# A change to a kernel

A Trainium2 kernel in raw Bass. Each change is traced through the code before it is run; then its result is given, and at the end why.

## The inputs

The reference program's inputs, by name, type and shape:

~~~text
x: float32 [64, 64, 256]
cond_8: float32 [64, 8]
L0_cond_W_base: float32 [256, 256]
L0_cond_b_base: float32 [256]
L0_cond_As: float32 [8, 16, 256]
L0_cond_Bs: float32 [8, 256, 16]
L0_ffn_gate_w: float32 [8, 256]
L0_ffn_w_gate: float32 [8, 256, 352]
L0_ffn_w_up: float32 [8, 256, 352]
L0_ffn_w_down: float32 [8, 352, 256]
L0_ffn_sw_gate: float32 [256, 704]
L0_ffn_sw_up: float32 [256, 704]
L0_ffn_sw_down: float32 [704, 256]
~~~

## The kernel

This version passes the check below. Parts that the changes do not touch are left out, as marked.

~~~python
from contextlib import ExitStack
import concourse.bass as bass
from concourse import mybir
F32 = mybir.dt.float32
F32R = mybir.dt.float32r
BF16 = mybir.dt.bfloat16
I32 = mybir.dt.int32
U32 = mybir.dt.uint32
ALU = mybir.AluOpType
ACT = mybir.ActivationFunctionType
AX = mybir.AxisListType
P = 128
TOPK = 2
LORA_SCALING = 2.0
ROUTED_SCALE = 2.5
def adaln_moe(nc, x, cond, w_base, b_base, lora_a, lora_b, gate_w, w_gate, w_up, w_down,
              sw_gate, sw_up, sw_down, out):
    NB, SEQ, D = x.shape
    E, RANK, _ = lora_a.shape
    F = w_gate.shape[2]
    T = NB * SEQ
    NT = T // P
    K = D // P
    ER = E * RANK
    NS = sw_gate.shape[1] // F
    NE = E + NS
    FULL = F // P
    REST = F - FULL * P
    FC = FULL + 1
    NBLK = (TOPK * T + E * (P - 1)) // P
    NBLKP = NBLK + NBLK % 2
    DX = D + E
    HOT0 = 5
    HOT1 = HOT0 + NT // 4
    NPRE = HOT1 + 1
    FIN_A = 3 * NPRE - NT + 2
    RANK_AT = 3
    MATH = ((0, 0, 0, 4), (0, 0, 4, 3), (4, 3, 4, 3))
    assert NPRE % 2 == 0 and FIN_A % 2 == 0 and FIN_A >= 2 and NPRE > FIN_A
    assert SEQ * 2 == P and K == 2 and ER == P and NS == 2 and E == 8 and REST > 0
    x_rows = x.rearrange("b s d -> (b s) d")
    out_rows = out.rearrange("b s d -> (b s) d")
    x1_dram = nc.dram_tensor("x1_rows", (T, D), F32, kind="Internal").ap()
    y_dram = nc.dram_tensor("y_slots", (NBLK * P, D), F32, kind="Internal").ap()
    base_dram = nc.dram_tensor("base_rows", (NPRE * P, D), F32, kind="Internal").ap()
    with ExitStack() as ctx:
        def sb(name, shape, dt=F32, where=ctx):
            return where.enter_context(nc.sbuf_tensor(name, shape, dt))
        def sem(name):
            return ctx.enter_context(nc.semaphore(name))
        bank = [ctx.enter_context(nc.psum_tensor(f"bank{i}", [P, 512], F32)) for i in range(8)]
        gu_h = sb("gu_h", [P, NE, K, 2 * F], F32R)
        dn_h = sb("dn_h", [P, NE, FC, D], F32R)
        with ExitStack() as own:
            gu_own = sb("gu_own", [P, NE, K, 2 * F], F32, own)
            dn_own = sb("dn_own", [P, NE, FC, D], F32, own)
        gu_l = sb("gu_l", [P, NE, K, 2 * F], F32R)
        dn_l = sb("dn_l", [P, NE, FC, D], F32R)
        ident = sb("ident", [P, P])
        spare = sb("spare", [1, 4])
        logits = sb("logits", [P, NT, E])
        top_w = [sb(f"top_w{c}", [P, NT]) for c in range(TOPK)]
# ... lines 63 to 67 left out
        rt_h = sb("rt_h", [P, D], F32R)
        rt_l = sb("rt_l", [P, D], F32R)
        act = sb("act", [P, F])
        g = sb("g", [P, FC * P])
        down_e = sb("down_e", [P, E])
        tri = sb("tri", [P, P], BF16)
        ones = sb("ones", [P, P], BF16)
        step128 = sb("step128", [P, NT])
        upto = sb("upto", [P, E, E])
        iota_row = sb("iota_row", [P, P])
        iota_blk = sb("iota_blk", [P, NBLKP])
        tok_id = sb("tok_id", [P, NT])
        mark = sb("mark", [P, NT + 1, E], BF16)
        with ExitStack() as proj:
            wa_h = sb("wa_h", [P, K, DX + ER], F32R, proj)
            wa_l = sb("wa_l", [P, K, DX + ER], F32R, proj)
            b_h = sb("b_h", [P, DX], F32R, proj)
            b_l = sb("b_l", [P, DX], F32R, proj)
            bias = sb("bias", [P, DX], F32, proj)
            w_tok = sb("w_tok", [P, NT, E], F32, proj)
            xin = [sb(f"xin{i}", [P, D], F32, proj) for i in range(4)]
            hw = sb("hw", [P, ER], F32, proj)
            hw_h = sb("hw_h", [P, P], F32R, proj)
            hw_l = sb("hw_l", [P, P], F32R, proj)
            with ExitStack() as raw:
                base_raw = sb("base_raw", [P, K, D], F32, raw)
                a_raw = sb("a_raw", [P, D], F32, raw)
# ... lines 95 to 101 left out
        with ExitStack() as ffn:
            gt_h = sb("gt_h", [P, FC * P], F32R, ffn)
            gt_l = sb("gt_l", [P, FC * P], F32R, ffn)
            y_sb = [sb(f"y_sb{i}", [P, D], F32, ffn) for i in range(2)]
            res = [sb(f"res{i}", [P, D], F32, ffn) for i in range(2)]
            with ExitStack() as route:
                R3 = [P, NT, E]
                with ExitStack() as math:
                    prob = sb("prob", R3, F32, math)
                    prob2 = sb("prob2", R3, F32, math)
                    pos = sb("pos", R3, F32, math)
                    tmp = sb("tmp", R3, BF16, math)
                    hot = [sb(f"hot{c}", R3, BF16, math) for c in range(TOPK)]
                    over = sb("over", [P, E, NT], BF16, math)
                row_hot = [[sb(f"row_hot{c}_{i}", [P, P], F32R, route) for i in range(4)] for c in range(TOPK)]
                blk_hot = [[sb(f"blk_hot{c}_{i}", [P, NBLKP], F32R, route) for i in range(4)] for c in range(TOPK)]
                red = sb("red", [P, NT], F32, route)
                top_v = [sb(f"top_v{c}", [P, NT], F32, route) for c in range(TOPK)]
                ee = sb("ee", [P, E, E], F32, route)
                nb = sb("nb", [P, E], F32, route)
                bend = sb("bend", [P, E], F32, route)
                bbase = sb("bbase", [P, E], F32, route)
                slot_f = sb("slot_f", [P, TOPK, NT], F32, route)
                part_i = sb("part_i", [P, TOPK, NT], I32, route)
                blk_of = sb("blk_of", [P, TOPK, NT], F32, route)
                row_of = sb("row_of", [P, TOPK, NT], F32, route)
                blk_cmp = sb("blk_cmp", [1, NBLKP, E], BF16, route)
                blk_ef = sb("blk_ef", [1, NBLKP], F32, route)
                pack_f = sb("pack_f", [1, NBLKP], F32, route)
            idx = [sb(f"idx{i}", [P, 1], I32, ffn) for i in range(2)]
            pick = [[sb(f"pick{c}_{i}", [P, D], F32, ffn) for i in range(2)] for c in range(TOPK)]
            pidx = [[sb(f"pidx{c}_{i}", [P, 1], I32, ffn) for i in range(2)] for c in range(TOPK)]
            e_res = [sb(f"e_res{i}", [P, D], F32, ffn) for i in range(2)]
            e_pick = [[sb(f"e_pick{c}_{i}", [P, D], F32, ffn) for i in range(2)] for c in range(TOPK)]
            e_pidx = [[sb(f"e_pidx{c}_{i}", [P, 1], I32, ffn) for i in range(2)] for c in range(TOPK)]
        s_ident = sem("s_ident")
        s_const = sem("s_const")
        s_cw = sem("s_cw")
        s_cx = sem("s_cx")
        s_cwt, s_gate, s_cwf = sem("s_cwt"), sem("s_gate"), sem("s_cwf")
        s_cwh, s_cwl = sem("s_cwh"), sem("s_cwl")
        s_raw = [sem(f"s_raw{u}") for u in range(2)]
        s_raw_end = [sem(f"s_raw_end{u}") for u in range(2)]
        s_whi, s_wlo = sem("s_whi"), sem("s_wlo")
        s_pool = sem("s_pool")
        s_xin = [sem(f"s_xin{i}") for i in range(4)]
        s_tx, s_txh, s_txl = sem("s_tx"), sem("s_txh"), sem("s_txl")
        s_main, s_hw, s_thw = sem("s_main"), sem("s_hw"), sem("s_thw")
        s_hwh, s_hwl = sem("s_hwh"), sem("s_hwl")
        s_p, s_x1, s_lg = sem("s_p"), sem("s_x1"), sem("s_lg")
        s_x1st = [sem(f"s_x1st{i}") for i in range(2)]
        s_r, s_exp, s_exp_in, s_gz = sem("s_r"), sem("s_exp"), sem("s_exp_in"), sem("s_gz")
        s_mark, s_rank = sem("s_mark"), sem("s_rank")
        s_hot = sem("s_hot")
        s_perm, s_routed, s_blk = sem("s_perm"), sem("s_routed"), sem("s_blk")
        def ffn_sems(tag):
            names = "row rt rth rtl G U act g gT gTh gTl D y".split()
            return {n: [sem(f"{tag}_{n}{i}") for i in range(2)] if n == "row" else sem(f"{tag}_{n}")
                    for n in names}
        fp, fe, fs = ffn_sems("pre"), ffn_sems("ex"), ffn_sems("post")
        s_yst = [sem(f"s_yst{i}") for i in range(2)]
        s_idx = sem("s_idx")
        s_bres = [sem(f"s_bres{i}") for i in range(2)]
        s_bout = [sem(f"s_bout{i}") for i in range(2)]
        s_res = [sem(f"s_res{i}") for i in range(2)]
# ... lines 167 to 172 left out
        TX, MAIN, THW = bank[0], bank[1:5], bank[5]
        XB, GB, UB, TB, YB, RANK_B, PERM_B = bank[0], bank[1], bank[2], bank[3], bank[4], bank[6], bank[7]
        def known(i, below):
            return isinstance(i, int) and i < below
        def three_pass(pe, o, lh, ll, rh, rl, start, stop, skip=False):
            pe.matmul(o, lh, rh, start=start, stop=False, skip_group_check=skip)
            pe.matmul(o, lh, rl, start=False, stop=False, skip_group_check=skip)
            return pe.matmul(o, ll, rh, start=False, stop=stop, skip_group_check=skip)
        def turns(eng, lo, hi, step, n=2, after=None):
            count = (hi - lo) // n
            if count:
                with eng.Fori(0, count) as j:
                    for u in range(n):
                        step(j * n + (lo + u), (lo + u) % n)
                        if after:
                            after(j, u)
            for i in range(lo + n * count, hi):
                step(i, i % n)
        def with_early(eng, step):
            def one(m, par):
                step(m, par, (m, par), None if known(m, 1) else (m - 1, 1 - par))
# ... lines 194 to 201 left out
        def half_of(i, par):
            return i // 2 if isinstance(i, int) else (i - par % 2) // 2
        def quarter_of(i, par):
            return i // 4 if isinstance(i, int) else (i - par) // 4
        def weight_parts(e):
            for k in range(K):
                yield tuple(w[:, bass.ds(e, 1), k, :].rearrange("p e f -> p (e f)") for w in (gu_own, gu_h, gu_l))
            yield tuple(w[:, bass.ds(e, 1), 0:FULL, :].rearrange("p e c d -> p (e c d)") for w in (dn_own, dn_h, dn_l))
            yield tuple(w[0:REST, bass.ds(e, 1), FULL, :].rearrange("p e d -> p (e d)") for w in (dn_own, dn_h, dn_l))
        def hots(v, t, buf):
            if not known(t, 4):
                v.wait_ge(s_perm, t - 3)
            for c in range(TOPK):
                v.tensor_scalar(row_hot[c][buf][:], iota_row[:], row_of[:, c, bass.ds(t, 1)], None, ALU.is_equal)
                ins = v.tensor_scalar(blk_hot[c][buf][:], iota_blk[:], blk_of[:, c, bass.ds(t, 1)],
                                      tok_id[:, bass.ds(t, 1)], ALU.is_equal, ALU.mult)
            ins.then_inc(s_hot, 1)
        @block.sync
        def _(sp):
            sp.dma_start(g_raw[:], gate_w).then_inc(s_cw, 16)
            sp.dma_start(base_raw[:], w_base.rearrange("(k p) c -> p k c", p=P)).then_inc(s_cw, 16)
            sp.dma_start(a_raw[:], lora_a.rearrange("e r c -> (e r) c")).then_inc(s_cw, 16)
            for k in range(K):
                sp.dma_start(b_raw[:, k, :].rearrange("p (e r) -> p e r", e=E),
                             lora_b[:, k * P:(k + 1) * P, :].rearrange("e o r -> o e r")).then_inc(s_cw, 16)
            for k in range(K):
                sp.dma_start(b_col[:, k:k + 1], b_base[k * P:(k + 1) * P].rearrange("(p a) -> p a", a=1)
                             ).then_inc(s_cw, 16)
            def load_rows(s, t, par, first):
                if not known(t, first + 2):
                    sp.wait_ge(s["rt"], t - (first + 1))
                sp.dma_start(rows[par][:], x1_dram[bass.ds(t * P, P), :]).then_inc(s["row"][par], 16)
            def load_x(t, par):
                if not known(t, 4):
                    sp.wait_ge(s_tx, t - 3)
                sp.dma_start(xin[par][:], x_rows[bass.ds(t * P, P), :]).then_inc(s_xin[par], 16)
            def store_x1(t, buf):
                sp.wait_ge(s_x1, t + 2)
                sp.dma_start(x1_dram[bass.ds(t * P, 2 * P), :].rearrange("(t p) d -> p t d", p=P),
                             x1[buf][:]).then_inc(s_x1st[buf], 16)
            def landed(n, u):
                if known(n, NE) and n == NE - 1:
                    return s_raw_end[u]
                if not known(n, 1):
                    sp.wait_ge(s_whi, n * 4 - (3 if u == 0 else 1))
                return s_raw[u]
            def load_gu(n):
                done = landed(n, 0)
                for w, sw, c in ((w_gate, sw_gate, 0), (w_up, sw_up, F)):
                    src = (sw[:, n * F:(n + 1) * F].rearrange("(k p) f -> p k f", p=P) if known(n, NS) else
                           w[bass.ds(n - NS, 1)].rearrange("e (k p) f -> p (e k) f", p=P))
                    sp.dma_start(gu_own[:, bass.ds(n, 1), :, c:c + F].rearrange("p e k f -> p (e k) f"),
                                 src).then_inc(done, 16)
            def load_dn(n):
                done = landed(n, 1)
                src = (sw_down[n * F:(n + 1) * F, :] if known(n, NS) else
                       w_down[bass.ds(n - NS, 1)].rearrange("e f d -> (e f) d"))
                sp.dma_start(dn_own[:, bass.ds(n, 1), 0:FULL, :].rearrange("p e c d -> p (e c) d"),
                             src[0:FULL * P, :].rearrange("(c p) d -> p c d", p=P)).then_inc(done, 16)
                sp.dma_start(dn_own[0:REST, bass.ds(n, 1), FULL, :].rearrange("p e d -> p (e d)"),
                             src[FULL * P:F, :]).then_inc(done, 16)
            def four(n):
                for u in range(4):
                    if not (isinstance(n, int) and 4 * n + u + 5 >= NT):
                        load_x(n * 4 + (u + 5), (u + 1) % 4)
                    if u % 2 == 0 and not known(n, 1):
                        store_x1(n * 4 + (u - 4), u // 2)
                    if u == 1:
                        load_gu(n + 1)
                    if u == 2:
                        load_dn(n + 1)
            load_x(0, 0)
            sp.dma_start(bias[:, 0:D], b_base.rearrange("(a o) -> a o", a=1).broadcast_to([P, D])).then_inc(s_cx, 16)
            for h in range(2):
                sp.dma_start(w_tok[h * SEQ:(h + 1) * SEQ, :, :],
# ... lines 277 to 288 left out
            four(NT // 4 - 2)
            sp.wait_ge(s_x1st[0], 16)
            for t in range(2):
                load_rows(fp, t, t, 0)
            four(NT // 4 - 1)
            def load_res(t, par, done):
                sp.dma_start(res[par][:], x_rows[bass.ds(t * P, P), :]).then_inc(done[par], 16)
            def store_base(t, par):
                sp.wait_ge(fp["y"], t + 1)
                sp.dma_start(base_dram[bass.ds(t * P, P), :], y_sb[par][:]).then_inc(s_bout[par], 16)
# ... lines 299 to 302 left out
            for p in range(2):
                sp.wait_ge(s_x1st[p], 16 * (NT // 4))
            for t in range(2):
                load_res(t, t, s_bres)
            def step_p(t, par):
                load_rows(fp, t, par, 0)
                store_base(t - 2, par)
                load_res(t, par, s_bres)
# ... lines 311 to 313 left out
            def store_y(i, par):
                sp.wait_ge(fe["y"], i + 1)
                sp.dma_start(y_dram[bass.ds(i * P, P), :], y_sb[par][:]).then_inc(s_yst[par], 16)
            turns(sp, 0, NBLK - 2, store_y)
            def store_out(u, par, ready):
                sp.wait_ge(*ready)
                sp.dma_start(out_rows[bass.ds((u + NPRE) * P, P), :], y_sb[par][:]).then_inc(s_out[par], 16)
            def store_early(q, par):
                sp.wait_ge(s_emix, q * 2 + 2)
                sp.dma_start(out_rows[bass.ds(q * P, P), :], e_res[par][:]).then_inc(s_eout[par], 16)
            def load_base(q, par):
                if not known(q, 2):
                    sp.wait_ge(s_eout[par], half_of(q, par) * 16)
                sp.dma_start(e_res[par][:], base_dram[bass.ds(q * P, P), :]).then_inc(s_eres[par], 16)
# ... lines 328 to 355 left out
        def _(pool):
            n_pool = [0]
            def link(ins):
                n_pool[0] += 1
                ins.then_inc(s_pool, 1)
                pool.wait_ge(s_pool, n_pool[0])
            def before_dma():
                pool.tensor_tensor(spare[0:1, 1:2], spare[0:1, 0:1], spare[0:1, 0:1], ALU.add)
            link(pool.memset(spare[:], 0.0))
            link(pool.memset(ident[:], 1.0))
            pool.affine_select(out=ident[:], in_=ident[:], compare_op=ALU.is_equal, fill=0.0, base=0,
                               pattern=[[-1, P]], channel_multiplier=1).then_inc(s_ident, 1)
            small = dict(allow_small_or_imprecise_dtypes=True)
            pool.memset(g[:, F:], 0.0).then_inc(s_gz, 1)
            pool.iota(down_e[:], pattern=[[-1, E]], base=E, channel_multiplier=0, **small)
            pool.iota(step128[:], pattern=[[P, NT]], base=0, channel_multiplier=0, **small)
            pool.iota(iota_row[:], pattern=[[1, P]], base=0, channel_multiplier=0, **small)
            pool.iota(iota_blk[:], pattern=[[1, NBLKP]], base=0, channel_multiplier=0, **small)
            pool.iota(tok_id[:], pattern=[[P, NT]], base=0, channel_multiplier=1, **small)
            pool.memset(ones[:], 1.0)
            link(pool.memset(tri[:], 1.0))
            link(pool.affine_select(out=tri[:], in_=tri[:], compare_op=ALU.is_gt, fill=0.0, base=0,
                                    pattern=[[1, P]], channel_multiplier=-1))
            link(pool.memset(upto[:], 1.0))
            link(pool.affine_select(out=upto[:], in_=upto[:], compare_op=ALU.is_ge, fill=0.0, base=0,
                                    pattern=[[1, E], [-1, E]], channel_multiplier=0))
            pool.memset(mark[:, NT, :], 0.0).then_inc(s_const, 1)
            def low_parts(n):
                for part, (own_ap, hi, lo) in enumerate(weight_parts(n)):
                    pool.wait_ge(s_whi, n * 4 + part + 1)
                    pool.tensor_tensor(lo, own_ap, hi.bitcast(F32), ALU.subtract).then_inc(s_wlo, 1)
            for n in range(NS):
                low_parts(n)
            with pool.Fori(NS, NE) as n:
                low_parts(n)
            pool.wait_ge(s_routed, 1)
            pool.wait_ge(fp["rt"], NPRE)
            def gather(i, par):
                if not known(i, 2):
                    pool.wait_ge(fe["rt"], i - 1)
                pool.tensor_copy(idx[par][:], perm_i[:, bass.ds(i, 1)]).then_inc(s_idx, 1)
                pool.wait_ge(s_idx, i + 1)
                before_dma()
                pool.indirect_dma_start(rows[par][:], None, x1_dram,
                                        bass.IndirectOffsetOnAxis(ap=idx[par][:, 0:1], axis=0)
                                        ).then_inc(fe["row"][par], 16)
            gather(0, 0)
            gather(1, 1)
# ... lines 404 to 406 left out
            def gather_y(t, count, to, to_idx, counted, landed):
                for c in range(TOPK):
                    pool.tensor_copy(to_idx[c][:], slot_i[:, c, bass.ds(t, 1)]).then_inc(counted, 1)
                    pool.wait_ge(counted, count + (c + 1))
                    before_dma()
                    pool.indirect_dma_start(to[c][:], None, y_dram,
                                            bass.IndirectOffsetOnAxis(ap=to_idx[c][:, 0:1], axis=0)
                                            ).then_inc(landed, 16)
            def gather_late(t, par):
                if not known(t, NPRE + 2):
                    pool.wait_ge(s_mix, (t - (NPRE + 1)) * 2)
                gather_y(t, (t - NPRE) * 2, [pick[c][par] for c in range(TOPK)],
                         [pidx[c][par] for c in range(TOPK)], s_pidx, s_pick[par])
            def gather_early(q, par):
                if not known(q, 2):
                    pool.wait_ge(s_emix, q * 2 - 2)
                gather_y(q, q * 2, [pick[par] for pick in e_pick], [pi[par] for pi in e_pidx], s_epidx, s_epick[par])
            def step_y(m, par, q, _):
                if q:
                    gather_early(*q)
                gather_late(m + (NPRE + 2), par)
# ... lines 428 to 430 left out
        def pe_turn_g(pe, s, i):
            pe.wait_ge(s["g"], i + 1)
            for c in range(FC):
                mm = pe.transpose(TB[:, c * P:(c + 1) * P], g[:, c * P:(c + 1) * P], ident[:])
            mm.then_inc(s["gT"], 1)
        def pe_gate_up(pe, s, e, rows_ready):
            pe.wait_ge(s["rtl"], rows_ready)
            for b, c, name in ((GB, 0, "G"), (UB, F, "U")):
                for k in range(K):
                    wh = gu_h[:, bass.ds(e, 1), k, c:c + F].rearrange("p e f -> p (e f)")
                    wl = gu_l[:, bass.ds(e, 1), k, c:c + F].rearrange("p e f -> p (e f)")
                    mm = three_pass(pe, b[:, 0:F], rt_h[:, k * P:(k + 1) * P], rt_l[:, k * P:(k + 1) * P],
                                    wh, wl, k == 0, k == K - 1)
                mm.then_inc(s[name], 1)
        def pe_turn_rows(pe, s, i, par):
            pe.wait_ge(s["row"][par], half_of(i, par) * 16 + 16)
            for k in range(K):
                mm = pe.transpose(XB[:, k * P:(k + 1) * P], rows[par][:, k * P:(k + 1) * P], ident[:])
            mm.then_inc(s["rt"], 1)
        def pe_down(pe, s, i, e, start, stop, between=None):
            pe.wait_ge(s["gTl"], i + 1)
            for c in range(FC):
# ... lines 453 to 457 left out
                mm = three_pass(pe, YB[:, 0:D], gt_h[0:n, c * P:(c + 1) * P], gt_l[0:n, c * P:(c + 1) * P],
                                wh, wl, start and c == 0, stop and c == FC - 1)
            mm.then_inc(s["D"], 1)
        def act_gt(sc, s, i):
            sc.wait_ge(s["gT"], i + 1)
            sc.copy(gt_h[:], TB[:, 0:FC * P]).then_inc(s["gTh"], 1)
        def act_silu(sc, s, i):
            sc.wait_ge(s["G"], i + 1)
            if not known(i, 1):
                sc.wait_ge(s["g"], i)
            sc.activation(act[:], GB[:, 0:F], ACT.Silu).then_inc(s["act"], 1)
        def act_rows(sc, s, i):
            sc.wait_ge(s["rt"], i + 1)
            sc.copy(rt_h[:], XB[:, 0:D]).then_inc(s["rth"], 1)
        def dve_gt(v, s, i):
            v.wait_ge(s["gTh"], i + 1)
            v.tensor_tensor(gt_l[:], TB[:, 0:FC * P], gt_h[:].bitcast(F32), ALU.subtract).then_inc(s["gTl"], 1)
        def dve_g(v, s, i):
            v.wait_ge(s["act"], i + 1)
            v.wait_ge(s["U"], i + 1)
            if not known(i, 1):
                v.wait_ge(s["gT"], i)
            v.tensor_tensor(g[:, 0:F], UB[:, 0:F], act[:], ALU.mult).then_inc(s["g"], 1)
        def dve_rows(v, s, i):
            v.wait_ge(s["rth"], i + 1)
            v.tensor_tensor(rt_l[:], XB[:, 0:D], rt_h[:].bitcast(F32), ALU.subtract).then_inc(s["rtl"], 1)
        def pe_shared(pe, s, u, par, last=False, early=None, late=None, before=None):
            if not known(u, 1):
                pe_turn_g(pe, s, u * 2 - 1)
# ... lines 487 to 501 left out
            if not known(u, 1):
                pe.wait_ge(s["y"], u)
            pe_down(pe, s, u * 2, 0, True, False)
        def pe_shared_end(pe, s, n):
            pe_turn_g(pe, s, 2 * n - 1)
            pe_down(pe, s, 2 * n - 1, 1, False, True)
        def act_shared(sc, s, u, last=False, mid=None, end=None, before=None):
            if not known(u, 1):
                act_gt(sc, s, u * 2 - 1)
# ... lines 511 to 514 left out
                before[1]()
            if mid:
                mid()
            act_gt(sc, s, u * 2)
            act_silu(sc, s, u * 2 + 1)
            if not last:
                act_rows(sc, s, u + 1)
            if end:
                end()
        @block.tensor
        def _(pe):
            pe.wait_ge(s_ident, 1)
            pe.wait_ge(s_cw, 16 * 7)
            for k in range(K):
                mm = pe.transpose(bank[3][:, k * E:(k + 1) * E], g_raw[:, k * P:(k + 1) * P], ident[0:E, 0:E])
            mm.then_inc(s_cwt, 1)
            for k in range(K):
                for o in range(K):
                    pe.transpose(bank[k][:, o * P:(o + 1) * P], base_raw[:, o, k * P:(k + 1) * P], ident[:])
                pe.transpose(bank[k][:, DX:DX + ER], a_raw[:, k * P:(k + 1) * P], ident[:])
                pe.transpose(bank[2][:, k * P:(k + 1) * P], b_raw[:, k, :], ident[:])
            pe.wait_ge(s_gate, 1)
            for k in range(K):
                for o in range(K):
                    pe.matmul(bank[k][:, D:DX], base_raw[:, o, k * P:(k + 1) * P], gate_t[:, o, :],
                              start=(o == 0), stop=(o == K - 1))
            for o in range(K):
                pe.matmul(bank[2][:, D:DX], b_raw[:, o, :], gate_t[:, o, :], start=(o == 0), stop=(o == K - 1))
            for o in range(K):
                mm = pe.matmul(bank[4][:, 0:E], b_col[:, o:o + 1].broadcast_to([P, P]), gate_t[:, o, :],
                               start=(o == 0), stop=(o == K - 1))
            mm.then_inc(s_cwf, 1)
            def turn_x(i, par):
                pe.wait_ge(s_xin[par], quarter_of(i, par) * 16 + 16)
                for k in range(K):
                    mm = pe.transpose(TX[:, k * P:(k + 1) * P], xin[par][:, k * P:(k + 1) * P], ident[:])
                mm.then_inc(s_tx, 1)
            def main(i, par, k):
                if k == 0 and not known(i, 4):
                    pe.wait_ge(s_lg, i - 3)
                mm = three_pass(pe, MAIN[par][:, 0:DX + ER], xt_h[par % 2][:, k * P:(k + 1) * P],
                                xt_l[par % 2][:, k * P:(k + 1) * P], wa_h[:, k, :], wa_l[:, k, :],
                                k == 0, k == K - 1)
                if k == K - 1:
                    mm.then_inc(s_main, 1)
            def turn_hw(i):
                pe.wait_ge(s_hw, i + 1)
                pe.transpose(THW[:, 0:P], hw[:], ident[:]).then_inc(s_thw, 1)
            def lora_out(i, par):
                pe.wait_ge(s_hwl, i + 1)
                three_pass(pe, MAIN[par][:, 0:DX], hw_h[:], hw_l[:], b_h[:], b_l[:], False, True,
                           skip=True).then_inc(s_p, 1)
            def step(i, par):
                pe.wait_ge(s_txl, i + 1)
                if not (isinstance(i, int) and i + 1 >= NT):
                    turn_x(i + 1, (par + 1) % 4)
                main(i, par, 0)
# ... lines 572 to 578 left out
            pe.wait_ge(s_cwh, K + 1)
            pe.wait_ge(s_cwl, K + 1)
            for i in range(4):
                step(i, i)
            turns(pe, 4, NT - 1, step, 4)
            step(NT - 1, (NT - 1) % 4)
            lora_out(NT - 2, (NT - 2) % 4)
            turn_hw(NT - 1)
            pe_turn_rows(pe, fp, 0, 0)
            lora_out(NT - 1, (NT - 1) % 4)
            def rank():
                pe.wait_ge(s_const, 1)
                pe.wait_ge(s_mark, 1)
                W = (NT + 1) * E
                pe.matmul(RANK_B[:, 0:W], tri[:], mark[:].rearrange("p t e -> p (t e)"), start=True, stop=True)
                for t in range(NT):
                    src = mark[:, t:t + 1, :].broadcast_to([P, NT - t, E])
                    mm = pe.matmul(RANK_B[:, (t + 1) * E:W], ones[:], src, start=False, stop=(t == NT - 1),
                                   skip_group_check=True)
                mm.then_inc(s_rank, 1)
            def perm(t, buf):
                pe.wait_ge(s_hot, t + 1)
                for c in range(TOPK):
                    mm = pe.matmul(PERM_B[:, 0:NBLKP], row_hot[c][buf][:], blk_hot[c][buf][:],
                                   start=isinstance(t, int) and t == 0 and c == 0,
                                   stop=isinstance(t, int) and t == NT - 1 and c == TOPK - 1)
                mm.then_inc(s_perm, 1)
            def perm_a(u):
                perm((u - HOT0) * 4, 0)
                perm((u - HOT0) * 4 + 1, 1)
            def perm_b(u):
                perm((u - HOT0) * 4 + 2, 2)
                perm((u - HOT0) * 4 + 3, 3)
            pe.wait_ge(s_wlo, 4 * NS)
            pe.wait_ge(s_lg, NT - 2)
            pe.wait_ge(s_gz, 1)
            for u in range(HOT0):
                pe_shared(pe, fp, u, u % 2, early=rank if u == RANK_AT else None)
            pe_shared(pe, fp, HOT0, HOT0 % 2, late=lambda: perm_a(HOT0))
            turns(pe, HOT0 + 1, HOT1, lambda u, par: pe_shared(
                pe, fp, u, par, early=lambda: perm_b(u - 1), late=lambda: perm_a(u)))
            pe_shared(pe, fp, NPRE - 1, (NPRE - 1) % 2, last=True, early=lambda: perm_b(NPRE - 2))
            pe_turn_rows(pe, fe, 0, 0)
            pe.wait_ge(s_wlo, 4 * NE)
            pe.wait_ge(s_blk, 1)
            def expert_of(i):
                return pe.value_load(blk_e[0:1, bass.ds(i, 1)], min_val=NS, max_val=NE - 1)
            def e_down(i, e, between=None):
                if known(i, 1):
                    pe.wait_ge(fp["y"], NPRE)
                else:
                    pe.wait_ge(fe["y"], i)
                pe_down(pe, fe, i, e, True, True, between)
            def e_step(i, e_prev, e, turn_next, between=None):
                pe_turn_g(pe, fe, i - 1)
                pe_gate_up(pe, fe, e, i + 1)
                turn_next()
                e_down(i - 1, e_prev, between)
# ... lines 637 to 646 left out
                def next_expert():
                    es.append(pe.snap(((word >> (3 * len(es))) & (E - 1)) + NS))
# ... lines 649 to 663 left out
        def _(sc):
# ... lines 665 to 673 left out
            def a_x(i, par):
                sc.wait_ge(s_tx, i + 1)
                if not known(i, 2):
                    sc.wait_ge(s_main, i - 1)
                sc.copy(xt_h[par % 2][:], TX[:, 0:D]).then_inc(s_txh, 1)
            def a_hw(i):
                sc.wait_ge(s_thw, i + 1)
                sc.copy(hw_h[:], THW[:, 0:P]).then_inc(s_hwh, 1)
            def high_parts(n, u):
                if u in (0, K):
                    if known(n, NE) and n == NE - 1:
                        sc.wait_ge(s_raw_end[u // K], 32)
                    else:
                        sc.wait_ge(s_raw[u // K], n * 32 + 32)
                for p, (own_ap, hi, _) in enumerate(weight_parts(n)):
                    if p == u or (u == K and p > K):
                        sc.copy(hi, own_ap).then_inc(s_whi, 1)
            def step(i, par):
                if not (isinstance(i, int) and i + 1 >= NT):
                    a_x(i + 1, par + 1)
                if not known(i, 1):
                    a_hw(i - 1)
# ... lines 696 to 714 left out
            def router_exp():
                sc.wait_ge(s_exp_in, 1)
                sc.activation(prob[:], pos[:], ACT.Exp).then_inc(s_exp, 1)
            act_shared(sc, fp, 1, mid=router_exp)
            for n in range(n_proj, NE):
                def some_high(*units):
                    for u in units:
                        high_parts(n, u)
# ... lines 723 to 725 left out
            def e_y(i, par):
                sc.wait_ge(fe["D"], i + 1)
                if known(i, 2):
                    sc.wait_ge(s_bout[par], 16 * (NPRE // 2))
                else:
                    sc.wait_ge(s_yst[par], half_of(i, par) * 16)
                sc.copy(y_sb[par][:], YB[:, 0:D]).then_inc(fe["y"], 1)
            def e_step(i, par):
                act_gt(sc, fe, i - 1)
                act_silu(sc, fe, i)
                if isinstance(i, int) and i == NBLK - 1:
                    act_rows(sc, fs, 0)
                else:
                    act_rows(sc, fe, i + 1)
                e_y(i - 1, 1 - par)
# ... lines 741 to 755 left out
        def _(v):
# ... lines 757 to 762 left out
            def v_x(i, par):
                v.wait_ge(s_txh, i + 1)
                v.tensor_tensor(xt_l[par % 2][:], TX[:, 0:D], xt_h[par % 2][:].bitcast(F32),
                                ALU.subtract).then_inc(s_txl, 1)
            def v_hw(i, par):
                v.wait_ge(s_main, i + 1)
                w = w_tok[:, bass.ds(i, 1), :].rearrange("p t (e r) -> p (t e) r", r=1).broadcast_to([P, E, RANK])
                v.scalar_tensor_tensor(out=hw[:].rearrange("p (e r) -> p e r", e=E),
                                       in0=MAIN[par][:, DX:DX + ER].rearrange("p (e r) -> p e r", e=E),
                                       scalar=LORA_SCALING, in1=w, op0=ALU.mult, op1=ALU.mult).then_inc(s_hw, 1)
            def v_hwl(i):
                v.wait_ge(s_hwh, i + 1)
                v.tensor_tensor(hw_l[:], THW[:, 0:P], hw_h[:].bitcast(F32), ALU.subtract).then_inc(s_hwl, 1)
            def v_x1(i, par):
                v.wait_ge(s_p, i + 1)
                if not known(i, 4) and par % 2 == 0:
                    v.wait_ge(s_x1st[par // 2], quarter_of(i, par) * 16)
                v.tensor_tensor(x1[par // 2][:, par % 2, :], MAIN[par][:, 0:D], bias[:, 0:D], ALU.add).then_inc(s_x1, 1)
                v.tensor_tensor(logits[:, bass.ds(i, 1), :].rearrange("p t e -> p (t e)"), MAIN[par][:, D:DX],
                                bias[:, D:DX], ALU.add).then_inc(s_lg, 1)
            def step(i, par):
                if not (isinstance(i, int) and i + 1 >= NT):
                    v_x(i + 1, par + 1)
                if not known(i, 2):
                    v_x1(i - 2, (par - 2) % 4)
                if not known(i, 1):
                    v_hwl(i - 1)
                v_hw(i, par)
# ... lines 791 to 800 left out
            count = [0]
            def link(ins, cost=2):
                count[0] += 1
                ins.then_inc(s_r, 1)
                v.wait_ge(s_r, count[0])
                return cost
            def small(ins):
                return link(ins, cost=1)
            def over_e(a):
                return a[:].rearrange("p (t o) -> p t o", o=1).broadcast_to([P, NT, E])
            def routing():
                v.wait_ge(s_const, 1)
                for p in range(2):
                    v.wait_ge(s_x1st[p], 16 * (NT // 4))
                v.wait_ge(s_lg, NT)
                yield link(v.tensor_reduce(red[:], logits[:], AX.X, ALU.max))
                v.tensor_tensor(pos[:], logits[:], over_e(red), ALU.subtract).then_inc(s_exp_in, 1)
                yield 2
                v.wait_ge(s_exp, 1)
                yield link(v.tensor_reduce(red[:], prob[:], AX.X, ALU.add))
                yield link(v.reciprocal(red[:], red[:]))
                yield link(v.tensor_tensor(prob[:], prob[:], over_e(red), ALU.mult))
                for c, p in enumerate((prob, prob2)):
                    yield link(v.tensor_reduce(top_v[c][:], p[:], AX.X, ALU.max))
                    yield link(v.tensor_tensor(tmp[:], p[:], over_e(top_v[c]), ALU.is_equal))
                    yield link(v.tensor_tensor(tmp[:], tmp[:], down_e[:].rearrange("p (o e) -> p o e", o=1)
                                               .broadcast_to([P, NT, E]), ALU.mult))
                    yield link(v.tensor_reduce(red[:], tmp[:], AX.X, ALU.max))
                    yield link(v.tensor_tensor(hot[c][:], tmp[:], over_e(red), ALU.is_equal))
                    if c == 0:
                        yield link(v.scalar_tensor_tensor(out=prob2[:].rearrange("p t e -> p (t e)"),
                                                          in0=hot[0][:].rearrange("p t e -> p (t e)"), scalar=-2.0,
                                                          in1=prob[:].rearrange("p t e -> p (t e)"),
                                                          op0=ALU.mult, op1=ALU.add))
                v.tensor_tensor(mark[:, 0:NT, :], hot[0][:], hot[1][:], ALU.add).then_inc(s_mark, 1)
                yield 1
                yield small(v.tensor_tensor(red[:], top_v[0][:], top_v[1][:], ALU.add))
                yield small(v.tensor_scalar(red[:], red[:], 1e-20, None, ALU.add))
                yield link(v.reciprocal(red[:], red[:]))
                for c in range(TOPK):
                    yield small(v.tensor_tensor(top_w[c][:], top_v[c][:], red[:], ALU.mult))
                    yield small(v.tensor_scalar(top_w[c][:], top_w[c][:], ROUTED_SCALE, None, ALU.mult))
                v.wait_ge(s_rank, 1)
                yield small(v.tensor_copy(nb[:], RANK_B[:, NT * E:(NT + 1) * E]))
                yield link(v.tensor_tensor(over[:], nb[:].rearrange("p (e o) -> p e o", o=1).broadcast_to([P, E, NT]),
                                           step128[:].rearrange("p (o t) -> p o t", o=1).broadcast_to([P, E, NT]),
                                           ALU.is_gt))
                yield link(v.tensor_reduce(nb[:], over[:], AX.X, ALU.add))
                yield small(v.tensor_tensor(ee[:], upto[:],
                                            nb[:].rearrange("p (o e) -> p o e", o=1).broadcast_to([P, E, E]), ALU.mult))
                yield small(v.tensor_reduce(bend[:], ee[:], AX.X, ALU.add))
                yield small(v.tensor_tensor(bbase[:], bend[:], nb[:], ALU.subtract))
                yield small(v.tensor_scalar(bbase[:], bbase[:], float(P), None, ALU.mult))
                yield link(v.tensor_tensor(pos[:], RANK_B[:, 0:NT * E].rearrange("p (t e) -> p t e", e=E),
                                           bbase[:].rearrange("p (o e) -> p o e", o=1).broadcast_to([P, NT, E]),
                                           ALU.add))
                for c in range(TOPK):
                    yield link(v.tensor_tensor(prob[:], pos[:], hot[c][:], ALU.mult))
                    yield link(v.tensor_reduce(slot_f[:, c, :], prob[:], AX.X, ALU.add))
                yield small(v.tensor_copy(slot_i[:], slot_f[:]))
                yield small(v.tensor_scalar(part_i[:], slot_i[:], 7, None, ALU.logical_shift_right))
                yield small(v.tensor_copy(blk_of[:], part_i[:]))
                yield small(v.tensor_scalar(part_i[:], slot_i[:], P - 1, None, ALU.bitwise_and))
                yield small(v.tensor_copy(row_of[:], part_i[:]))
            def block_experts():
                yield link(v.tensor_tensor(blk_cmp[:],
                                           iota_blk[0:1, :].rearrange("p (b o) -> p b o", o=1)
                                           .broadcast_to([1, NBLKP, E]),
                                           bend[0:1, :].rearrange("p (o e) -> p o e", o=1).broadcast_to([1, NBLKP, E]),
                                           ALU.is_ge), 4)
                yield link(v.tensor_reduce(blk_ef[:], blk_cmp[:], AX.X, ALU.add), 4)
                yield small(v.tensor_scalar(blk_ef[:], blk_ef[:], float(E - 1), None, ALU.min))
                yield small(v.tensor_scalar(blk_e[:], blk_ef[:], float(NS), None, ALU.add))
                W = NBLKP - 4
# ... lines 875 to 880 left out
            def wait_x(u, par):
                v.wait_ge(s_bres[par], half_of(u, par) * 16 + 16)
            def some(todo, cost):
                while cost > 0:
                    cost -= next(todo, cost)
            def final(s, u, par, counted):
                v.wait_ge(s["D"], u * 2 + 2)
                if not known(u, 2):
                    v.wait_ge(counted[par], half_of(u, par) * 16)
                v.tensor_tensor(y_sb[par][:], YB[:, 0:D], res[par][:], ALU.add).then_inc(s["y"], 1)
            def shared(s, u, par, counted, last=False, mid=None, end=None, early=None, late=None):
                if not known(u, 1):
                    dve_gt(v, s, u * 2 - 1)
# ... lines 894 to 908 left out
            def base_tile(u, par, **other):
                if not known(u, 1):
                    wait_x(u - 1, 1 - par)
                shared(fp, u, par, s_bout, **other)
            def with_math(u, todo, costs, last=False):
                base_tile(u, u % 2, last=last, **{
                    place: (lambda cost=cost: some(todo, cost)) for place, cost in zip(("early", "mid", "late", "end"), costs)})
            def hot_pair(u, k):
                for q in range(2):
                    hots(v, (u - HOT0) * 4 + (2 * k + q), 2 * k + q)
            todo = routing()
            for u in range(HOT0):
                with_math(u, todo, MATH[min(u, 2)])
            some(todo, 1000)
            def hot_tile(u, par):
                base_tile(u, par, mid=lambda: hot_pair(u, 0), end=lambda: hot_pair(u, 1))
            hot_tile(HOT0, HOT0 % 2)
            turns(v, HOT0 + 1, HOT1, hot_tile)
            def list_out():
                v.wait_ge(s_perm, NT)
                v.tensor_copy(perm_i[:], PERM_B[:, 0:NBLKP]).then_inc(s_routed, 1)
            assert HOT1 == NPRE - 1
            todo = block_experts()
            base_tile(HOT1, HOT1 % 2, last=True, early=lambda: some(todo, 4), mid=lambda: (list_out(), some(todo, 4)),
                      late=lambda: some(todo, 1000))
            def e_step(i, par):
                dve_gt(v, fe, i - 1)
                dve_g(v, fe, i)
                if isinstance(i, int) and i == NBLK - 1:
                    dve_rows(v, fs, 0)
                else:
                    dve_rows(v, fe, i + 1)
# ... lines 941 to 950 left out
            def add_picks(to, picks, t, counted, n):
                for c in range(TOPK):
                    v.scalar_tensor_tensor(out=to[:], in0=picks[c][:], scalar=top_w[c][:, bass.ds(t, 1)],
                                           in1=to[:], op0=ALU.mult, op1=ALU.add).then_inc(counted, 1)
                    if c == 0:
                        v.wait_ge(counted, n + 1)
            def mix(u, par, to):
                v.wait_ge(s_pick[par], half_of(u, par) * 32 + 32)
                add_picks(to, [pick[c][par] for c in range(TOPK)], u + NPRE, s_mix, u * 2)
            def mix_early(q, par):
                v.wait_ge(s_eres[par], half_of(q, par) * 16 + 16)
                v.wait_ge(s_epick[par], half_of(q, par) * 32 + 32)
                add_picks(e_res[par], [e_pick[c][par] for c in range(TOPK)], q, s_emix, q * 2)
            def out_tile(m, par, _, last_q):
                v.wait_ge(s_res[par], half_of(m, par) * 16 + 16)
                shared(fs, m + 1, 1 - par, s_out,
                       early=None if known(m, 1) else lambda: mix(m - 1, 1 - par, y_sb[1 - par]),
                       late=(lambda: mix_early(*last_q)) if last_q else None)
# ... lines 969 to 973 left out
            def end():
                v.wait_ge(fs["y"], n - 1)
                mix(n - 2, n % 2, y_sb[n % 2])
                v.wait_ge(s_res[(n - 1) % 2], (n - 1) // 2 * 16 + 16)
                mix(n - 1, (n - 1) % 2, res[(n - 1) % 2])
# ... lines 979 to 984 left out
_INS = ['x', 'cond_8', 'L0_cond_W_base', 'L0_cond_b_base', 'L0_cond_As', 'L0_cond_Bs', 'L0_ffn_gate_w',
        'L0_ffn_w_gate', 'L0_ffn_w_up', 'L0_ffn_w_down', 'L0_ffn_sw_gate', 'L0_ffn_sw_up', 'L0_ffn_sw_down']
def kernel(**inputs):
# ... lines 988 to 993 left out
    for name in _INS:
        a = _np.ascontiguousarray(inputs[name])
        arrays[f"in_{name}_dram"] = a
        args.append(nc.dram_tensor(f"in_{name}_dram", a.shape, _mybir.dt.from_np(a.dtype), kind="ExternalInput").ap())
    args.append(nc.dram_tensor("out_0_dram", inputs['x'].shape, _mybir.dt.float32, kind="ExternalOutput").ap())
# ... lines 999 to 1002 left out
~~~

## The check

Each version is built for the chip and then run in the instruction-level simulator with its race detector on. The run must end, and the outputs must be finite and agree with the reference within bounds. A version can fail by a data race, a semaphore race, a deadlock, NaN or inf, wrong values, a read of memory that it has not written, or a refusal by the build. The simulator fills memory that was never written with NaN and refuses most reads of bytes that still belong to an earlier tile.

## Change 1, to the kernel above

~~~diff
--- before.py
+++ after.py
@@ -34,7 +34,7 @@
     HOT1 = HOT0 + NT // 4
     NPRE = HOT1 + 1
     FIN_A = 3 * NPRE - NT + 2
-    RANK_AT = 3
+    RANK_AT = 4
     MATH = ((0, 0, 0, 4), (0, 0, 4, 3), (4, 3, 4, 3))
     assert NPRE % 2 == 0 and FIN_A % 2 == 0 and FIN_A >= 2 and NPRE > FIN_A
     assert SEQ * 2 == P and K == 2 and ER == P and NS == 2 and E == 8 and REST > 0
@@ -77,7 +77,8 @@
         iota_row = sb("iota_row", [P, P])
         iota_blk = sb("iota_blk", [P, NBLKP])
         tok_id = sb("tok_id", [P, NT])
-        mark = sb("mark", [P, NT + 1, E], BF16)
+        PAD = NT // 2
+        mark = sb("mark", [P, PAD + NT + 1, E], BF16)
         with ExitStack() as proj:
             wa_h = sb("wa_h", [P, K, DX + ER], F32R, proj)
             wa_l = sb("wa_l", [P, K, DX + ER], F32R, proj)
@@ -113,6 +114,7 @@
                     tmp = sb("tmp", R3, BF16, math)
                     hot = [sb(f"hot{c}", R3, BF16, math) for c in range(TOPK)]
                     over = sb("over", [P, E, NT], BF16, math)
+                    upto_tile = [sb(f"upto_tile{i}", [P, PAD + NT, E], BF16, math) for i in range(2)]
                 row_hot = [[sb(f"row_hot{c}_{i}", [P, P], F32R, route) for i in range(4)] for c in range(TOPK)]
                 blk_hot = [[sb(f"blk_hot{c}_{i}", [P, NBLKP], F32R, route) for i in range(4)] for c in range(TOPK)]
                 red = sb("red", [P, NT], F32, route)
@@ -136,7 +138,7 @@
             e_pidx = [[sb(f"e_pidx{c}_{i}", [P, 1], I32, ffn) for i in range(2)] for c in range(TOPK)]
         s_ident = sem("s_ident")
         s_const = sem("s_const")
-        s_cw = sem("s_cw")
+        s_cw, s_cb = sem("s_cw"), sem("s_cb")
         s_cx = sem("s_cx")
         s_cwt, s_gate, s_cwf = sem("s_cwt"), sem("s_gate"), sem("s_cwf")
         s_cwh, s_cwl = sem("s_cwh"), sem("s_cwl")
@@ -151,7 +153,7 @@
         s_p, s_x1, s_lg = sem("s_p"), sem("s_x1"), sem("s_lg")
         s_x1st = [sem(f"s_x1st{i}") for i in range(2)]
         s_r, s_exp, s_exp_in, s_gz = sem("s_r"), sem("s_exp"), sem("s_exp_in"), sem("s_gz")
-        s_mark, s_rank = sem("s_mark"), sem("s_rank")
+        s_mark, s_sums, s_rank = sem("s_mark"), sem("s_sums"), sem("s_rank")
         s_hot = sem("s_hot")
         s_perm, s_routed, s_blk = sem("s_perm"), sem("s_routed"), sem("s_blk")
         def ffn_sems(tag):
@@ -223,10 +225,10 @@
             sp.dma_start(a_raw[:], lora_a.rearrange("e r c -> (e r) c")).then_inc(s_cw, 16)
             for k in range(K):
                 sp.dma_start(b_raw[:, k, :].rearrange("p (e r) -> p e r", e=E),
-                             lora_b[:, k * P:(k + 1) * P, :].rearrange("e o r -> o e r")).then_inc(s_cw, 16)
+                             lora_b[:, k * P:(k + 1) * P, :].rearrange("e o r -> o e r")).then_inc(s_cb, 16)
             for k in range(K):
                 sp.dma_start(b_col[:, k:k + 1], b_base[k * P:(k + 1) * P].rearrange("(p a) -> p a", a=1)
-                             ).then_inc(s_cw, 16)
+                             ).then_inc(s_cb, 16)
             def load_rows(s, t, par, first):
                 if not known(t, first + 2):
                     sp.wait_ge(s["rt"], t - (first + 1))
@@ -379,15 +381,31 @@
             link(pool.memset(upto[:], 1.0))
             link(pool.affine_select(out=upto[:], in_=upto[:], compare_op=ALU.is_ge, fill=0.0, base=0,
                                     pattern=[[1, E], [-1, E]], channel_multiplier=0))
-            pool.memset(mark[:, NT, :], 0.0).then_inc(s_const, 1)
+            pool.memset(mark[:, 0:PAD, :], 0.0)
+            pool.memset(mark[:, PAD + NT, :], 0.0).then_inc(s_const, 1)
             def low_parts(n):
                 for part, (own_ap, hi, lo) in enumerate(weight_parts(n)):
                     pool.wait_ge(s_whi, n * 4 + part + 1)
                     pool.tensor_tensor(lo, own_ap, hi.bitcast(F32), ALU.subtract).then_inc(s_wlo, 1)
             for n in range(NS):
                 low_parts(n)
-            with pool.Fori(NS, NE) as n:
+            with pool.Fori(NS, NE - 1) as n:
                 low_parts(n)
+            for p in range(2):
+                pool.wait_ge(s_x1st[p], 16 * (NT // 4))
+            pool.wait_ge(s_lg, NT)
+            for buf in upto_tile:
+                link(pool.memset(buf[:, 0:PAD, :], 0.0))
+            pool.wait_ge(s_mark, 1)
+            src, d, step = mark, 1, 0
+            while d < NT:
+                dst = upto_tile[step % 2]
+                link(pool.tensor_tensor(dst[:, PAD:PAD + NT, :], src[:, PAD:PAD + NT, :],
+                                        src[:, PAD - d:PAD + NT - d, :], ALU.add))
+                src, d, step = dst, 2 * d, step + 1
+            assert d == 2 * PAD and src is upto_tile[(step - 1) % 2]
+            pool.tensor_copy(spare[0:1, 3:4], spare[0:1, 0:1]).then_inc(s_sums, 1)
+            low_parts(NE - 1)
             pool.wait_ge(s_routed, 1)
             pool.wait_ge(fp["rt"], NPRE)
             def gather(i, par):
@@ -524,7 +542,7 @@
         @block.tensor
         def _(pe):
             pe.wait_ge(s_ident, 1)
-            pe.wait_ge(s_cw, 16 * 7)
+            pe.wait_ge(s_cw, 16 * 3)
             for k in range(K):
                 mm = pe.transpose(bank[3][:, k * E:(k + 1) * E], g_raw[:, k * P:(k + 1) * P], ident[0:E, 0:E])
             mm.then_inc(s_cwt, 1)
@@ -532,6 +550,8 @@
                 for o in range(K):
                     pe.transpose(bank[k][:, o * P:(o + 1) * P], base_raw[:, o, k * P:(k + 1) * P], ident[:])
                 pe.transpose(bank[k][:, DX:DX + ER], a_raw[:, k * P:(k + 1) * P], ident[:])
+            pe.wait_ge(s_cb, 16 * 4)
+            for k in range(K):
                 pe.transpose(bank[2][:, k * P:(k + 1) * P], b_raw[:, k, :], ident[:])
             pe.wait_ge(s_gate, 1)
             for k in range(K):
@@ -588,14 +608,13 @@
             lora_out(NT - 1, (NT - 1) % 4)
             def rank():
                 pe.wait_ge(s_const, 1)
-                pe.wait_ge(s_mark, 1)
+                pe.wait_ge(s_sums, 1)
                 W = (NT + 1) * E
-                pe.matmul(RANK_B[:, 0:W], tri[:], mark[:].rearrange("p t e -> p (t e)"), start=True, stop=True)
-                for t in range(NT):
-                    src = mark[:, t:t + 1, :].broadcast_to([P, NT - t, E])
-                    mm = pe.matmul(RANK_B[:, (t + 1) * E:W], ones[:], src, start=False, stop=(t == NT - 1),
-                                   skip_group_check=True)
-                mm.then_inc(s_rank, 1)
+                sums = upto_tile[(NT.bit_length() - 2) % 2]
+                pe.matmul(RANK_B[:, 0:W], tri[:], mark[:, PAD:, :].rearrange("p t e -> p (t e)"),
+                          start=True, stop=False)
+                pe.matmul(RANK_B[:, 0:W], ones[:], sums[:, PAD - 1:, :].rearrange("p t e -> p (t e)"),
+                          start=False, stop=True).then_inc(s_rank, 1)
             def perm(t, buf):
                 pe.wait_ge(s_hot, t + 1)
                 for c in range(TOPK):
@@ -832,7 +851,7 @@
                                                           in0=hot[0][:].rearrange("p t e -> p (t e)"), scalar=-2.0,
                                                           in1=prob[:].rearrange("p t e -> p (t e)"),
                                                           op0=ALU.mult, op1=ALU.add))
-                v.tensor_tensor(mark[:, 0:NT, :], hot[0][:], hot[1][:], ALU.add).then_inc(s_mark, 1)
+                v.tensor_tensor(mark[:, PAD:PAD + NT, :], hot[0][:], hot[1][:], ALU.add).then_inc(s_mark, 1)
                 yield 1
                 yield small(v.tensor_tensor(red[:], top_v[0][:], top_v[1][:], ALU.add))
                 yield small(v.tensor_scalar(red[:], red[:], 1e-20, None, ALU.add))
~~~

### Trace

1. The diff, hunk by hunk.
 - `RANK_AT` 3 -> 4: the shared tile in which PE calls `rank`.
 - `mark` grows by `PAD = NT // 2` leading tile columns.
 - `upto_tile[0..1]`, BF16 `[P, PAD + NT, E]`, are added in the `math` stack.
 - `s_cb` is split from `s_cw`. `s_sums` is new.
 - The `b_raw` and `b_col` loads count on `s_cb`.
 - GpSimd zeroes the pad of `mark`. Its `Fori` stops at `NE - 1`. It waits on `s_x1st`, `s_lg` and `s_mark`, builds prefix sums in `upto_tile`, signals `s_sums`, then runs `low_parts(NE - 1)`.
 - PE waits `s_cw` 48, later `s_cb` 64, and its `b_raw` transposes move to a second loop.
 - `rank` becomes two matmuls into `RANK_B`.
 - The DVE writes `mark[:, PAD:PAD + NT, :]`.

2. Sizes. `NPRE = 6 + NT/4` must be even, so NT is a multiple of 8. `FIN_A = 20 - NT/4` and `NPRE > FIN_A` give NT > 28. `RANK_B[:, 0:(NT + 1) * E]` must fit 512 fp32, so NT <= 63. The new `assert d == 2 * PAD` requires a power of two. Hence NT = 32, PAD = 16, T = 4096, NPRE = 14, NE = 10. NBLK = (8192 + 1016) // 128 = 71, and NBLKP = 72.

3. Load semaphores. `s_cw` now has `g_raw`, `base_raw` and `a_raw`: 3 * 16 = 48, the full count. `s_cb` has 2 + 2 loads, 64 in full. `b_raw` and `b_col` are read by PE only after `pe.wait_ge(s_cb, 16 * 4)`. Each wait is for the whole total, so no partial count can satisfy it. Closed.

4. Do the prefix sums come out right? The trips are d = 1, 2, 4, 8, 16, writing tiles 0, 1, 0, 1, 0. The lowest source start at d = 16 is `PAD - 16 = 0`, inside the tensor. After the loop d = 32 = 2 * PAD and `src` is tile 0. PE picks `(NT.bit_length() - 2) % 2 = (6 - 2) % 2 = 0`, the same tile. `sums[:, PAD - 1:, :]` is indices 15..47, or 33 columns: a zero, then inclusive sums of tiles 0..31. Output column t therefore receives the total before tile t, and column 32 the grand total. Counts are at most 32, exact in BF16. `start=True, stop=False` followed by `start=False, stop=True` over the same 264 columns is one ordinary group. The values are right.

5. Who writes the pads? `pool.memset(mark[:, 0:PAD, :], 0.0)` precedes the memset that signals `s_const`. The DVE waits `s_const` before it can signal `s_mark`, and GpSimd waits `s_mark` before it reads `mark`. Both `upto_tile` pads are memset with `link`. Each scan step is linked too, so the Trainium skill's GPSIMD Engine Reference warning about consecutive Pool instructions is met by a semaphore wait. `spare[0:1, 0:1]` was memset and linked at the start. All operands are SBUF, which GpSimd may access.

6. Does the new wait block the weight chain? `low_parts(NE - 1)` now follows `s_mark`. PE wants `s_wlo` at `4 * NE` only after the pre tiles, whereas `rank` needs `s_sums`, issued before that last part. `landed` waits on `s_whi`, not on `s_wlo`. The first `pe.wait_ge(s_wlo, 4 * NS)` is met by the first two experts. No cycle here.

7. Where does the DVE wait for the rank? Costs through tile 2 consume up to the `tmp` multiply of c = 1. In tile 3, early gives `red` and `hot[1]`; mid gives `mark` and two adds on `red`; late gives the reciprocal and two `top_w` steps; end gives the last two `top_w` steps. One unit of cost remains, so end of tile 3 executes `v.wait_ge(s_rank, 1)`. PE issues `rank` at early of tile 4. Does PE need anything the DVE does after that end? Before it, `pe_turn_g(pe, s, 7)` needs g count 8. The exact place of `early` in `pe_shared`, and of `end` in `shared`, is in left-out lines. This stays open and is not counted as a finding.

8. Is `upto_tile` memory free of its former owner? The `proj` buffers share those addresses. GpSimd waits `s_x1st` for both buffers at 16 * 8 and `s_lg` at NT, the same retirements that `routing` takes before its first write. Closed.

9. Is it free of its later neighbours in `route`? The `math` stack closes before `row_hot` is allocated, so both start at the same offset. Bytes per partition in `math`: `prob`, `prob2`, `pos` 3 * 1024 = 3072; `tmp`, two `hot`, `over` 4 * 512 = 2048; sum 5120. Each `upto_tile` is 48 * 8 * 2 = 768. Tile 0 is 5120..5888 and tile 1 is 5888..6656.
 After the close, `row_hot` is 8 * 512 = 4096 and `blk_hot` is 8 * 72 * 4 = 2304, ending at 6400. Then `red` is 6400..6528, `top_v[0]` 6528..6656, `top_v[1]` from 6656. Before the change `math` ended at 5120, below `red`. Now tile 1 covers `red` and `top_v[0]` whole. All these sizes are multiples of 32 bytes; only a coarser 64-byte rounding of the 288-byte `blk_hot` rows would move `red` to 6656.

10. Are those accesses ordered? The pad memset of tile 1 covers 5888..6144 only, which misses `red`. The scan step with d = 2 writes `dst[:, PAD:PAD + NT, :]`, 6144..6656, hence `red` and `top_v[0]`; d = 8 does so again. Both run after `pool.wait_ge(s_mark, 1)`. After its `s_mark` increment the DVE runs `v.tensor_tensor(red[:], top_v[0][:], top_v[1][:], ALU.add)`, the 1e-20 add, the reciprocal and `top_w[c] = top_v[c] * red`, all before `v.wait_ge(s_rank, 1)`. GpSimd waits on nothing from those DVE instructions. The DVE waits on nothing from GpSimd there either: its `link` waits are on its own `s_r`. The pair is unordered, and the DVE can also write `red` over partial sums that step d = 4 reads.

11. Later reuse of `row_hot` and `blk_hot` over tile 0 is safe: `hots` runs after `routing` has passed `s_rank`, when the matmuls have read `sums`.

12. Weighing. Steps 9 and 10 give an unordered pair on every schedule, given contiguous stack placement: GpSimd scan writes against DVE `red` and `top_v[0]`. If it were not reported, the top weights would be wrong. The open question of step 7 would appear later, at end of tile 3, and rests on unseen lines. The forecast is a data race in SBUF.

Verdict before the run: it fails with a data race (chance of passing: 17 in 100).

### Result

The version read memory that it had not written, or went out of bounds.

~~~text
RuntimeError: Attempt to read data for sbuf tensor top_v0 (id: 93) accessed memory that's potentially conflicting with
  - upto_tile1 (line 48, 
~~~

## Trying a fix

Steps 9 and 10 found this: `top_v0` (id 93) is read while `upto_tile1` owns its bytes; "line 48" belongs to `upto_tile1`, after which the message is cut. Waiting alone would still destroy `top_v0`, so `red` and `top_v` need bytes outside the `math` overlay.

~~~diff
--- before.py
+++ after.py
@@ -108,4 +108,6 @@
             with ExitStack() as route:
                 R3 = [P, NT, E]
+                red = sb("red", [P, NT], F32, route)
+                top_v = [sb(f"top_v{c}", [P, NT], F32, route) for c in range(TOPK)]
                 with ExitStack() as math:
                     prob = sb("prob", R3, F32, math)
@@ -118,6 +120,4 @@
                 row_hot = [[sb(f"row_hot{c}_{i}", [P, P], F32R, route) for i in range(4)] for c in range(TOPK)]
                 blk_hot = [[sb(f"blk_hot{c}_{i}", [P, NBLKP], F32R, route) for i in range(4)] for c in range(TOPK)]
-                red = sb("red", [P, NT], F32, route)
-                top_v = [sb(f"top_v{c}", [P, NT], F32, route) for c in range(TOPK)]
                 ee = sb("ee", [P, E, E], F32, route)
                 nb = sb("nb", [P, E], F32, route)
~~~

`red` and `top_v` take 384 bytes below `math`, which then ends at 7040, under the unchanged end of `route`. Tile 1 now meets `blk_hot` and `ee`, both first written after `s_rank`, hence after the scan. The main risk is the deadlock left open in step 7: the DVE waits `s_rank` at the end of tile 3, and the place of `early` in `pe_shared` is left out. Chance of passing: 77 in 100.

The patched version deadlocked.

~~~text
DeadlockException: Deadlock detected!
simulate(): machine quiescent with 25 timeline(s) still parked — deadlock:
  core 0 I-1506: parked on DeviceAcquire { device: Engine { engine: PE, component: WAIT_STAGE }, role: OTHER, parts: DeviceParts { mask: 65535, mode: 0 } }
  core 0 I-1506: parked on SemWait { wait: SyncWait { sync_type: semaphore, id: 156, ant_name: Some("pre_gTl"), wait_mode: sem_ge_imm, wait_value: Some(8), wait_reg: None }, receive_overhead_ns: 29 }
  core 0 I-1507: parked on DeviceAcquire { device: Engine { engine: PE, component: WAIT_STAGE }, role: OTHER, parts: DeviceParts { mask: 65535, mode: 0 } }
  core 0 I-1508: parked on DeviceAcquire { device: Engine { engine: PE, component: WAIT_STAGE }, role: OTHER, parts: DeviceParts { mask: 65535, mode: 0 } }
[cut]
~~~

### A second try, on top of the first

The run shows the first fault gone; the deadlock left open in step 7, which it hid, now shows. I-1506 on PE waits for `pre_gTl` at 8, which is `pe_down` of half tile 7, likely ahead of `early` in the left-out part of tile 4. The list is cut. The DVE supplies that eighth count by `dve_gt` at the start of tile 4, but by the costs of step 7 it waits for `s_rank` at the end of tile 3, with one unit left. `RANK_AT = 4` set this off, since `rank` lies behind that `pe_down`. A repair has to keep that wait out of tile 3. The end of tile 4 restores the old relation: same tile, `rank` at `early`, wait at `end`; going back to `RANK_AT = 3` would undo the change's intent.

~~~diff
--- before.py
+++ after.py
@@ -36,5 +36,5 @@
     FIN_A = 3 * NPRE - NT + 2
     RANK_AT = 4
-    MATH = ((0, 0, 0, 4), (0, 0, 4, 3), (4, 3, 4, 3))
+    MATH = ((0, 0, 0, 4), (0, 0, 4, 3), (4, 3, 4, 3), (4, 3, 4, 2), (0, 0, 0, 4))
     assert NPRE % 2 == 0 and FIN_A % 2 == 0 and FIN_A >= 2 and NPRE > FIN_A
     assert SEQ * 2 == P and K == 2 and ER == P and NS == 2 and E == 8 and REST > 0
@@ -938,5 +938,5 @@
             todo = routing()
             for u in range(HOT0):
-                with_math(u, todo, MATH[min(u, 2)])
+                with_math(u, todo, MATH[u])
             some(todo, 1000)
             def hot_tile(u, par):
~~~

Tile 3 now ends exactly after the last `top_w` step: 4, 3, 4 and 2 units, none left over. The DVE enters tile 4, gives `pre_gTl` its eighth count and waits for `s_rank` only at the end; `some(todo, 1000)` finishes the rest. The risk is `s_sums`: GpSimd needs `s_whi` for its earlier weights, and the ACT tiles that supply it are partly left out. They likely run before tile 4. Chance of passing: 83 in 100.

The patched version passed the check.

The run confirms that the separate placement and the later `s_rank` wait together cure both faults; the second run no longer reported the refused read (not run on a chip). "Waiting alone would still destroy `top_v0`" is false: GpSimd could wait for the `top_w` steps before scanning, giving up overlap. The place of `early` was guessed from left-out lines. "A repair has to keep that wait out of tile 3" is too strict: `RANK_AT = 3` would put `rank` back in the tile of its wait and keep the rest of the change, though that was not run. The patch gives up rank-dependent DVE work before the end of tile 4.

## Why change 1 failed

The check refuses most reads of bytes that belong to another tile, so a tensor may share a closed stack's bytes only if, byte by byte, its live time keeps clear of the live time of the scratch there. Before the change `math` ended at 5120, below `red` and `top_v`.

The deadlock follows a second rule: an engine must not wait for a signal while it still has to supply, later in its own program order, a count that the signal's producer needs first. Before the change `rank` and the wait for it stood in the same tile.

A chip would be harmed by the overlap (not run): the GpSimd scan writes and the DVE accesses that follow the `s_mark` increment and precede the `s_rank` wait have no semaphore between them, and the Trainium skill's architecture page calls unsynced concurrent access to the same memory a real hazard. Weights or prefix sums could be overwritten.

The trace in hindsight. Steps 9 and 10 reached the first cause. Step 12 went wrong in the kind of failure: it forecast "a data race in SBUF" and did not test the overlap against the check's own rule that most reads of bytes still belonging to an earlier tile are refused. `top_v[0]` is read after the scan can have written over it, so the refusal was the outcome to weigh first.

The rounding caveat in step 9 is settled by the message: `red` at 6656 would have left `top_v0` clear of `upto_tile1`. Step 11 is wrong to put `row_hot` over tile 0: `row_hot` ends at 4096 and tile 0 begins at 5120. Only `blk_hot` at 4096..6400 covers tile 0, and also the first 512 bytes of tile 1; the same `s_rank` wait orders it.

Step 7 placed the rank wait correctly and asked the right question, but left it open. The second run answered it with a deadlock, and the patched version passes with that wait at the end of tile 4.

To carry over. When a scratch buffer is added to a stack whose bytes later tensors reuse, add up both layouts and look for a later tensor whose live time meets that of the scratch. If one is read after the scratch was written over it, weigh the simulator's ownership refusal before its race report. When a producer is moved later, check that the wait for it still comes after every count that the producer needs first from the waiting engine.
